# A change to a kernel

A Trainium2 kernel in Tile for eight cores. Each change is traced through the code before it is run; then its result is given, and at the end why.

## The inputs

From the reference program:

~~~python
kernel_name = 'mk_seq_preln_d1_jaxref_r8_4f601a'
_drawn_inputs = setup_float32
def setup_float32(seed: int=0):
    np.random.seed(seed)
    _w = jnp.asarray
    def _L0_attn_setup():
        import jax, jax.numpy as jnp
        import numpy as np
        DIM = 128
        B, T = (4, 512)
        CAP = 10.0
        EPS_N = 1e-06
        EPS_RMS = 1e-08
        def softcap(x, a=CAP):
            return a * jnp.tanh(x / a)
        key = jax.random.key(0)
        k1, k2 = jax.random.split(key)
        x = jax.random.normal(k1, (B, T, DIM), dtype=jnp.float32)
        W = jax.random.normal(k2, (DIM, 4 * DIM), dtype=jnp.float32) / np.sqrt(DIM)
        b = jnp.zeros((4 * DIM,), dtype=jnp.float32)
        input_bias = -jnp.ones((DIM,), dtype=jnp.float32)
        scale = jnp.ones((DIM,), dtype=jnp.float32)
        return {'x': x, 'W': W, 'b': b, 'input_bias': input_bias, 'scale': scale}
    _L0_attn_in = _L0_attn_setup()
    def _L0_ffn_setup():
        import jax, jax.numpy as jnp
        import numpy as np
        B, S, D, H, E, K, F = (1, 128, 128, 16, 8, 2, 512)
        def layernorm(x, g, b, eps=1e-05):
            m = x.mean(-1, keepdims=True)
            v = ((x - m) ** 2).mean(-1, keepdims=True)
            return (x - m) * jax.lax.rsqrt(v + eps) * g + b
        key = jax.random.key(0)
        ks = jax.random.split(key, 8)
        n = lambda k, shape, sc: jax.random.normal(k, shape, dtype=jnp.float32) * sc
        return {'x': n(ks[0], (B, S, D), 1.0), 'w_qkv': n(ks[1], (D, 3 * D), D ** (-0.5)), 'w_o': n(ks[2], (D, D), D ** (-0.5)), 'g1': jnp.ones((D,), jnp.float32), 'b1': jnp.zeros((D,), jnp.float32), 'wg': n(ks[3], (D, E), D ** (-0.5)), 'w1': n(ks[4], (E, D, F), D ** (-0.5)), 'bb1': jnp.zeros((E, F), jnp.float32), 'w2': n(ks[5], (E, F, D), F ** (-0.5)), 'bb2': jnp.zeros((E, D), jnp.float32), 'g2': jnp.ones((D,), jnp.float32), 'b2': jnp.zeros((D,), jnp.float32)}
    _L0_ffn_in = _L0_ffn_setup()
    _d = {'L0_attn_x': _L0_attn_in['x'], 'L0_attn_W': _L0_attn_in['W'], 'L0_attn_b': _L0_attn_in['b'], 'L0_attn_input_bias': _L0_attn_in['input_bias'], 'L0_attn_scale': _L0_attn_in['scale'], 'L0_ffn_w_qkv': _L0_ffn_in['w_qkv'], 'L0_ffn_w_o': _L0_ffn_in['w_o'], 'L0_ffn_g1': _L0_ffn_in['g1'], 'L0_ffn_b1': _L0_ffn_in['b1'], 'L0_ffn_wg': _L0_ffn_in['wg'], 'L0_ffn_w1': _L0_ffn_in['w1'], 'L0_ffn_bb1': _L0_ffn_in['bb1'], 'L0_ffn_w2': _L0_ffn_in['w2'], 'L0_ffn_bb2': _L0_ffn_in['bb2'], 'L0_ffn_g2': _L0_ffn_in['g2'], 'L0_ffn_b2': _L0_ffn_in['b2']}
    _x0 = _d['L0_attn_x']
    _d['L0_attn_x'] = jax.random.normal(jax.random.fold_in(jax.random.key(0), 1), (32, 256, 128), dtype=_x0.dtype)
    del _x0
    return _d
def setup_float32(seed=0):
    import zlib
    import numpy as np
    out = dict(_drawn_inputs(seed))
    spreads = {'L0_attn_b': (0.0, 0.1),
     'L0_attn_input_bias': (-1.0, 0.6),
     'L0_attn_scale': (1.0, 0.2),
     'L0_ffn_g1': (1.0, 0.2),
     'L0_ffn_b1': (0.0, 0.1),
     'L0_ffn_bb1': (0.0, 0.427),
     'L0_ffn_bb2': (0.0, 0.301),
     'L0_ffn_g2': (1.0, 0.2),
     'L0_ffn_b2': (0.0, 0.1)}
    factors = {}
    for name, (base, spread) in spreads.items():
        noise = np.random.default_rng([zlib.crc32(name.encode()), seed]).standard_normal(out[name].shape)
        drawn = base * np.exp(spread * noise) if base else spread * noise
        out[name] = jnp.asarray(drawn.astype(out[name].dtype))
    for name, factor in factors.items():
        out[name] = (out[name] * factor).astype(out[name].dtype)
    return out
def setup_inputs():
    return {k: jnp.asarray(v).astype(jnp.bfloat16) for k, v in setup_float32(0).items()}
~~~

## The kernel

This version passes the check below.

~~~python
import contextlib
from concourse import bass, mybir
from concourse.libnrt import PhysicalAddress, get_dma_mask_from_physical, logical_to_physical_core_id
from concourse.masks import make_identity
BF = mybir.dt.bfloat16
F32 = mybir.dt.float32
I32 = mybir.dt.int32
U32 = mybir.dt.uint32
ACT = mybir.ActivationFunctionType
OP = mybir.AluOpType
AX = mybir.AxisListType
LO, HI = 1e-30, 1e30
def input_shard_spec():
    return {"L0_attn_x": (("core_a", "core_b", "hbm"), None, None)}
def kernel(tc, ins, outs):
    nc = tc.nc
    x_d = ins["L0_attn_x"]
    out_d = outs[0]
    NB, S, D, E = 4, 256, 128, 8
    V, G, A, P, SY = nc.vector, nc.gpsimd, nc.scalar, nc.tensor, nc.sync
    def after(later, earlier):
        tc.add_manual_dep(later.ins, earlier.ins.name,
                          mybir.DependencyInfo(mybir.DependencyClass.NoSync, mybir.DependencyReason.DATA), reason="table order")
    es = contextlib.ExitStack()
    with es:
        cst = es.enter_context(tc.sbuf_pool(name="cst", bufs=1))
        wk = es.enter_context(tc.sbuf_pool(name="wk", bufs=2))
        per = es.enter_context(tc.sbuf_pool(name="per", bufs=1))
        front = es.enter_context(contextlib.ExitStack())
        front.enter_context(tc.block(name="front", schedule_with_timeline_sim=True))
        load_a = A.preload_act_table_set("natural_log_exp_and_others")
        x_n = per.tile([128, 8, D], BF, name="x_n")
        SY.dma_start(out=x_n[:, 0:2], in_=x_d[0].rearrange("(t p) d -> p t d", p=128))
        SY.dma_start(out=x_n[:, 2:4], in_=x_d[1].rearrange("(t p) d -> p t d", p=128))
        W = cst.tile([128, 512], BF, name="W")
        SY.dma_start(out=W[:], in_=ins["L0_attn_W"][:, :])
        SY.dma_start(out=x_n[:, 4:8], in_=x_d[2:4].rearrange("b (t p) d -> p (b t) d", p=128))
        rA = cst.tile([32, 128], BF, name="rA")
        G.memset(rA[:], 0.0)
        rB = cst.tile([64, 128], BF, name="rB")
        SY.dma_start(out=rA[1:5, :], in_=ins["L0_attn_b"][:].rearrange("(g d) -> g d", d=128))
        SY.dma_start(out=rA[0:1, :], in_=ins["L0_attn_input_bias"][:].unsqueeze(0))
        G.memset(rB[:], 0.0)
        SY.dma_start(out=rB[0:1, :], in_=ins["L0_attn_scale"][:].unsqueeze(0))
        SY.dma_start(out=rB[1:2, :], in_=ins["L0_ffn_g1"][:].unsqueeze(0))
        SY.dma_start(out=rB[2:3, :], in_=ins["L0_ffn_b1"][:].unsqueeze(0))
        SY.dma_start(out=rB[32:64, :], in_=ins["L0_ffn_bb1"][:, :].rearrange("e (c p) -> (e c) p", p=128))
        x_sb = per.tile([128, 8, D], BF, name="x_sb")
        SY.dma_start(out=x_sb[:].rearrange("p (b t) d -> p b (t d)", t=2), in_=x_d[:].rearrange("b (p t) d -> p b (t d)", t=2))
        wqkv = cst.tile([128, 384], BF, name="wqkv")
        SY.dma_start(out=wqkv[:], in_=ins["L0_ffn_w_qkv"][:, :])
        wo = cst.tile([128, 128], BF, name="wo")
        SY.dma_start(out=wo[:], in_=ins["L0_ffn_w_o"][:, :])
        wg = cst.tile([128, E], BF, name="wg")
        SY.dma_start(out=wg[:], in_=ins["L0_ffn_wg"][:, :])
        w1 = cst.tile([128, E, 512], BF, name="w1")
        w2 = cst.tile([128, E, 4, 128], BF, name="w2")
        for q in range(2):
            SY.dma_start(out=w1[:, 4 * q:4 * q + 4], in_=ins["L0_ffn_w1"][4 * q:4 * q + 4].rearrange("e d f -> d e f"))
            SY.dma_start(out=w2[:, 4 * q:4 * q + 4], in_=ins["L0_ffn_w2"][4 * q:4 * q + 4].rearrange("e (c f) d -> f e c d", f=128))
        bb2 = cst.tile([E, 128], BF, name="bb2")
        SY.dma_start(out=bb2[:], in_=ins["L0_ffn_bb2"][:, :])
        g2 = cst.tile([128, 128], BF, name="g2")
        SY.dma_start(out=g2[:], in_=ins["L0_ffn_g2"][:].partition_broadcast(128))
        b2 = cst.tile([128, 128], BF, name="b2")
        SY.dma_start(out=b2[:], in_=ins["L0_ffn_b2"][:].partition_broadcast(128))
        ident = cst.tile([128, 128], BF, name="ident")
        make_identity(nc, ident[:])
        mhalf = cst.tile([128, 8], F32, name="mhalf")
        G.memset(mhalf[:], -0.5)
        ebase = cst.tile([128, 4], F32, name="ebase")
        G.memset(ebase[:], 2.718281828459045)
        iota8 = cst.tile([128, E], I32, name="iota8")
        G.iota(iota8[:], pattern=[[1, E]], base=0, channel_multiplier=0)
        io8 = cst.tile([128, E], F32, name="io8")
        G.tensor_copy(out=io8[:], in_=iota8[:])
        ones1 = cst.tile([128, 1], BF, name="ones1")
        V.memset(ones1[:], 1.0)
        eps5 = cst.tile([128, 1], F32, name="eps5")
        V.memset(eps5[:], 1e-5)
        eps8 = cst.tile([128, 1], F32, name="eps8")
        V.memset(eps8[:], 1e-8)
        v9 = per.tile([128, 8, 16, 9], BF, name="v9")
        G.memset(v9[:], 1.0)
        hs = cst.tile([128, 2, 4], F32, name="hs")
        hm = cst.tile([128, 2, 4, 256], BF, name="hm")
        x1 = per.tile([128, 8, D], F32, name="x1")
        xn2 = per.tile([128, 8, D], BF, name="xn2")
        hT = per.tile([128, NB * S], BF, name="hT")
        wgt = per.tile([128, 8, E], F32, name="wgt")
        oN = per.tile([128, 8, D], BF, name="oN")
        acc = per.tile([128, 8, D], F32, name="acc")
        pcB = cst.tile([128, 64], F32, name="pcB")
        gb = cst.tile([128, 4], F32, name="gb")
        dscale = cst.tile([128, 128], BF, name="dscale")
        rd_all = per.tile([128, NB, 2, 16], F32, name="rd_all")
        GRP = ((0, 2), (2, 1), (3, 1))
        mine = [per.tile([128, 2 * n, D], BF, name="mine%d" % i) for i, (_, n) in enumerate(GRP)]
        every = [per.tile([128, 8, n, 2 * D], BF, name="every%d" % i) for i, (_, n) in enumerate(GRP)]
        ps = es.enter_context(tc.psum_pool(name="ps", bufs=2))
        ps1 = es.enter_context(tc.psum_pool(name="ps1", bufs=1))
        gates, lnx, last_g = [], [], [None]
        def stats(src, nm, aft=None):
            n = len(src)
            st = wk.tile([128, n, 6], F32, name=nm + "st")
            mv = wk.tile([128, n, 2], F32, name=nm + "mv")
            for t in range(n):
                i = V.bn_stats(out=st[:, t], in_=src[t])
                if aft is not None:
                    after(i, aft)
            for t in range(n):
                V.bn_aggr(out=mv[:, t], in_=st[:, t])
            return mv
        def rstd_pool(mv, nm):
            n = mv.shape[1]
            rs = wk.tile([128, n], F32, name=nm + "rs")
            ve = wk.tile([128, n], F32, name=nm + "ve")
            G.tensor_scalar(out=ve[:], in0=mv[:, :, 1], scalar1=1e-5, scalar2=1.0, op0=OP.add, op1=OP.mult)
            G.tensor_tensor(out=rs[:], in0=ve[:], in1=mhalf[:, 0:n], op=OP.pow)
            return rs
        def pow_act(src, power, eps, nm, scale=1.0, shape=(128, 2)):
            l = wk.tile(list(shape), F32, name=nm + "l")
            o = wk.tile(list(shape), F32, name=nm + "o")
            if eps is None:
                i = A.activation(out=l[:], in_=src, func=ACT.Ln, scale=scale)
            else:
                i = A.activation(out=l[:], in_=src, func=ACT.Ln, scale=scale, bias=eps[:, 0:1])
            j = A.activation(out=o[:], in_=l[:], func=ACT.Exp, scale=power)
            lnx.append((i, j))
            return o
        def col(ap, i):
            return ap[:, bass.ds(i, 1)].rearrange("p a d -> p (a d)")
        def unperm(ap):
            return ap.rearrange("d (t p) -> d p t", t=2)
        def tok(ap, t):
            return ap.rearrange("d (p t) -> d p t", t=2)[:, :, t]
        sg, h_v = {}, {}
        def ln1(b, mv, rs):
            xn = wk.tile([128, 2, D], BF, name="xn")
            for t in range(2):
                V.tensor_scalar(out=xn[:, t], in0=x_n[:, 2 * b + t], scalar1=mv[:, t, 0:1], scalar2=rs[:, t:t + 1], op0=OP.subtract, op1=OP.mult)
            xp = ps.tile([128, 256], BF, name="xp", tag="pa")
            for t in range(2):
                P.transpose(out=xp[:, t * 128:(t + 1) * 128], in_=xn[:, t], identity=ident[:])
            xnT = wk.tile([128, 256], BF, name="xnT")
            ev = V.tensor_copy(out=xnT[:], in_=xp[:])
            gA = ps.tile([128, 2, 256], F32, name="gA", tag="sc")
            gB = ps1.tile([128, 2, 256], F32, name="gB", tag=("nd", "pb")[b % 2])
            gp = {0: gA[:, 0], 1: gA[:, 1], 3: gB[:, 0], 2: gB[:, 1]}
            for g in (0, 1, 3, 2):
                P.matmul(gp[g], lhsT=W[:, g * 128:(g + 1) * 128], rhs=xnT[:], start=True, stop=True)
            r = []
            for g, s in ((0, 0.1), (1, 0.5), (3, 1.0), (2, 0.5)):
                o = wk.tile([128, 256], F32, name="g%d" % g, bufs=4)
                gates.append(A.activation(out=o[:], in_=gp[g], func=ACT.Tanh, scale=s, bias=gb[:, g:g + 1]))
                r.append(o)
                if g == 0:
                    Ei = wk.tile([128, 256], F32, name="Ei", bufs=4)
                    gates.append(A.activation(out=Ei[:], in_=o[:], func=ACT.Exp, scale=10.0))
                    r.append(Ei)
                elif g == 1:
                    F = wk.tile([128, 256], F32, name="F", bufs=4)
                    V.tensor_scalar(out=F[:], in0=o[:], scalar1=-0.5, scalar2=0.5, op0=OP.mult, op1=OP.add)
                    r.append(F)
            sg[b] = r
            return ev
        km_all = per.tile([128, NB, 4, 256], BF, name="km_all")
        qm_all = per.tile([128, NB, 4, 256], BF, name="qm_all")
        xT_all = per.tile([128, NB, 256], BF, name="xT_all")
        def pre_s(b):
            ti, Ei, tf, F, tz, to = sg[b]
            ET = wk.tile([128, 256], F32, name="ET", bufs=4)
            G.tensor_tensor(out=ET[:], in0=Ei[:], in1=tz[:], op=OP.mult)
            Mx = wk.tile([128, 256], F32, name="Mx")
            Nn = wk.tile([128, 256], F32, name="Nn", bufs=4)
            Cc = wk.tile([128, 256], F32, name="Cc")
            Co = wk.tile([128, 256], F32, name="Co", bufs=4)
            i0 = V.tensor_tensor_scan(out=Mx[:], data0=F[:], data1=Ei[:], initial=1.0, op0=OP.mult, op1=OP.max)
            i1 = V.tensor_tensor_scan(out=Nn[:], data0=F[:], data1=Ei[:], initial=0.0, op0=OP.mult, op1=OP.add)
            V.scalar_tensor_tensor(out=Nn[:], in0=Mx[:], scalar=1e-6, in1=Nn[:], op0=OP.mult, op1=OP.add)
            i2 = V.tensor_tensor_scan(out=Cc[:], data0=F[:], data1=ET[:], initial=0.0, op0=OP.mult, op1=OP.add)
            if b > 0:
                for i in (i0, i1, i2):
                    after(i, gate_v[min(b, 2)])
                og = wk.tile([128, 256], F32, name="og")
                A.activation(out=og[:], in_=to[:], func=ACT.Copy, scale=0.5, bias=0.5)
                G.tensor_tensor(out=Co[:], in0=og[:], in1=Cc[:], op=OP.mult)
                sg[b] += [Nn, Co]
                return
            V.scalar_tensor_tensor(out=Co[:], in0=to[:], scalar=1.0, in1=Cc[:], op0=OP.add, op1=OP.mult)
            rec = wk.tile([128, 256], F32, name="rec0", bufs=1)
            h = wk.tile([128, 256], BF, name="h")
            for q in range(2):
                z = slice(q * 128, (q + 1) * 128)
                V.reciprocal(out=rec[:, z], in_=Nn[:, z])
            for q in range(2):
                z = slice(q * 128, (q + 1) * 128)
                gate_v[1] = V.scalar_tensor_tensor(out=h[:, z], in0=Co[:, z], scalar=0.5, in1=rec[:, z], op0=OP.mult, op1=OP.mult)
            sg[b].append(h)
        gate_v = {}
        def pre_h(b):
            if b == 0:
                h = sg[b][-1]
            else:
                Nn, Co = sg[b][-2:]
                h = wk.tile([128, 256], BF, name="h")
                rec = pow_act(Nn[:], -1.0, None, "rn", shape=(128, 256))
                V.tensor_tensor(out=h[:], in0=Co[:], in1=rec[:], op=OP.mult)
            yield
            sq = wk.tile([128, 256], BF, name="sq")
            if b == 1:
                A.activation(out=sq[:], in_=h[:], func=ACT.Square)
            else:
                V.tensor_tensor(out=sq[:], in0=h[:], in1=h[:], op=OP.mult)
            hp = ps1.tile([128, 2, 136], F32, name="hp", tag="pb")
            for t in range(2):
                P.matmul(hp[:, t, 0:128], lhsT=tok(h[:], t), rhs=dscale[:], start=True, stop=True)
            for t in range(2):
                P.matmul(hp[:, t, 128:129], lhsT=tok(sq[:], t), rhs=ones1[:], start=True, stop=True)
            yield
            rinv = pow_act(hp[:, :, 128], -0.5, eps8, "ri", scale=1.0 / 128)
            for t in range(2):
                V.scalar_tensor_tensor(out=x1[:, 2 * b + t], in0=hp[:, t, 0:128], scalar=rinv[:, t:t + 1], in1=x_sb[:, 2 * b + t], op0=OP.mult, op1=OP.add)
        def pre_b(b):
            mv = stats([x1[:, 2 * b + t] for t in range(2)], "l2")
            rs = pow_act(mv[:, :, 1], -0.5, eps5, "l2r")
            for t in range(2):
                V.tensor_scalar(out=xn2[:, 2 * b + t], in0=x1[:, 2 * b + t], scalar1=mv[:, t, 0:1], scalar2=rs[:, t:t + 1], op0=OP.subtract, op1=OP.mult)
            yield
            xp2 = ps.tile([128, 256], BF, name="xp2", tag="pa")
            for t in range(2):
                P.transpose(out=xp2[:, t * 128:(t + 1) * 128], in_=xn2[:, 2 * b + t], identity=ident[:])
            xn2T = xT_all[:, b]
            V.tensor_copy(out=xn2T.rearrange("d (p t) -> d p t", t=2), in_=unperm(xp2[:]))
            qp = ps.tile([128, 256], F32, name="qp", tag="pa")
            kp = ps.tile([128, 256], F32, name="kp", tag="pa")
            for g, o in enumerate((qp, kp)):
                P.matmul(o[:], lhsT=wqkv[:, g * 128:(g + 1) * 128], rhs=xn2T, start=True, stop=True)
            vp = (ps1 if b == 0 else ps).tile([128, 2, 128], F32, name="vp", tag="nd" if b == 0 else "pa")
            for t in range(2):
                P.matmul(vp[:, t], lhsT=xn2T[:, t * 128:(t + 1) * 128], rhs=wqkv[:, 256:384], start=True, stop=True)
            qT = wk.tile([128, 256], BF, name="qT")
            V.tensor_copy(out=qT[:], in_=qp[:])
            for z in range(2):
                m = slice(2 * z, 2 * z + 2)
                i = V.tensor_tensor(out=qm_all[:, b, m], in0=hm[:, 0, m], in1=qT[:].unsqueeze(1).to_broadcast([128, 2, 256]), op=OP.mult)
            vo, vi = v9[:, 2 * b:2 * b + 2, :, 0:8], vp[:].rearrange("p t (h i) -> p t h i", i=8)
            if b == 0:
                gate_v[2] = i
                for j in range(4):
                    A.activation(out=km_all[:, b, j], in_=kp[:], func=ACT.Copy, scale=hs[:, 1, j:j + 1])
                    if j == 0:
                        A.activation(out=vo, in_=vi, func=ACT.Copy)
            else:
                kT = wk.tile([128, 256], BF, name="kT")
                A.activation(out=kT[:], in_=kp[:], func=ACT.Copy)
                V.tensor_tensor(out=km_all[:, b], in0=hm[:, 1], in1=kT[:].unsqueeze(1).to_broadcast([128, 4, 256]), op=OP.mult)
                yield
                V.tensor_copy(out=vo, in_=vi)
            yield
        def norm_o(o, rd, nd):
            V.reciprocal(out=rd, in_=nd[:, :, :, 8])
            V.tensor_tensor(out=o.rearrange("p t (h i) -> p t h i", i=8), in0=nd[:, :, :, 0:8],
                            in1=rd.unsqueeze(3).to_broadcast([128, 2, 16, 8]), op=OP.mult)
        def av(b, nd, hd, first, blocks):
            for lhsT, kt, qt in blocks:
                P.matmul(nd[:, qt, hd], lhsT=lhsT, rhs=v9[:, 2 * b + kt, hd], start=first, stop=False, skip_group_check=True)
                first = False
        def attn(b):
            qv, km = qm_all[:, b].rearrange("p m (t q) -> p t m q", t=2), km_all[:, b]
            nd = ps1.tile([128, 2, 16, 9], F32, name="nd")
            prev = None
            for u in range(9):
                if u < 8:
                    j, m = u // 2, 2 * (u % 2)
                    sc = ps.tile([128, 8, 128], F32, name="sc", tag="sc")
                    P.matmul(sc[:, 0:4], lhsT=km[:, j, 0:128], rhs=qv[:, :, m:m + 2], start=True, stop=True)
                    P.matmul(sc[:, 4:6], lhsT=km[:, j, 128:256], rhs=qv[:, 1, m:m + 2], start=True, stop=True)
                    pr = wk.tile([128, 3, 2, 128], BF, name="pr", bufs=6)
                    A.activation(out=pr[:], in_=sc[:, 0:6].rearrange("p (c h) q -> p c h q", h=2), func=ACT.Exp, scale=8 ** -0.5)
                    dv = pr[:, 0:3:2]
                    G.affine_select(out=dv, in_=dv, pattern=[[0, 2], [0, 2], [1, 128]], compare_op=OP.is_ge, fill=0.0, base=0, channel_multiplier=-1)
                    yield
                if u > 0:
                    for j in range(2):
                        av(b, nd, 2 * u - 2 + j, u == 1 and j == 0, ((prev[:, 0, j], 0, 0), (prev[:, 1, j], 0, 1), (prev[:, 2, j], 1, 1)))
                prev = pr
            norm_o(oN[:, 2 * b:2 * b + 2], rd_all[:, b], nd)
            yield
        def attn_exact(b):
            with tc.For_i(0, 4, 1) as m:
                nd = ps1.tile([128, 2, 4, 9], F32, name="nd")
                qx = wk.tile([128, 256], BF, name="qx", bufs=1)
                V.tensor_copy(out=qx[:].unsqueeze(1), in_=qm_all[:].rearrange("p b m q -> p (b m) q")[:, bass.ds(4 * b + m, 1)])
                kx = wk.tile([128, 4, 256], BF, name="kx", bufs=1)
                V.tensor_copy(out=kx[:].unsqueeze(1), in_=km_all[:, bass.ds(b, 1)])
                vx = wk.tile([128, 2, 4, 9], BF, name="vx", bufs=1)
                for j in range(4):
                    V.tensor_copy(out=vx[:, :, j], in_=v9[:, bass.ds(2 * b, 2)].rearrange("p t h i -> p t (h i)")[:, :, bass.ds(36 * j + 9 * m, 9)])
                for j in range(4):
                    for qt in range(2):
                        n = 128 * (qt + 1)
                        sc = ps.tile([128, 2, 512], F32, name="scx", tag="sc")
                        P.matmul(sc[:, 0, 0:n], lhsT=qx[:, qt * 128:qt * 128 + 128], rhs=kx[:, j, 0:n], start=True, stop=True)
                        sx = wk.tile([128, 256], F32, name="sx")
                        V.tensor_scalar_mul(sx[:, 0:n], sc[:, 0, 0:n], 8 ** -0.5)
                        G.affine_select(out=sx[:, 0:n], in_=sx[:, 0:n], pattern=[[-1, n]], compare_op=OP.is_ge, fill=-3.0e38, base=128 * qt, channel_multiplier=1)
                        nm = wk.tile([128, 1], F32, name="nm")
                        V.tensor_reduce(out=nm[:], in_=sx[:, 0:n], axis=AX.X, op=OP.max, negate=True)
                        px = wk.tile([128, 256], BF, name="px")
                        A.activation(out=px[:, 0:n], in_=sx[:, 0:n], func=ACT.Exp, bias=nm[:, 0:1])
                        tp = ps.tile([128, 256], BF, name="tp", tag="pa")
                        for kt in range(qt + 1):
                            P.transpose(out=tp[:, kt * 128:(kt + 1) * 128], in_=px[:, kt * 128:(kt + 1) * 128], identity=ident[:])
                        pt = wk.tile([128, 256], BF, name="ptx")
                        V.tensor_copy(out=pt[:, 0:n], in_=tp[:, 0:n])
                        for kt in range(qt + 1):
                            P.matmul(nd[:, qt, j], lhsT=pt[:, kt * 128:(kt + 1) * 128], rhs=vx[:, kt, j],
                                     start=(j == 0 and qt == 0), stop=False, skip_group_check=True)
                rdx = wk.tile([128, 2, 4], F32, name="rdx")
                V.reciprocal(out=rdx[:], in_=nd[:, :, :, 8])
                ox = wk.tile([128, 2, 4, 8], BF, name="ox")
                V.tensor_tensor(out=ox[:], in0=nd[:, :, :, 0:8], in1=rdx[:].unsqueeze(3).to_broadcast([128, 2, 4, 8]), op=OP.mult)
                for j in range(4):
                    V.tensor_copy(out=oN[:, bass.ds(2 * b, 2), bass.ds(32 * j + 8 * m, 8)], in_=ox[:, :, j])
        def post(b, tag="pb"):
            tp = ps1.tile([128, 256], BF, name="otp", tag=tag)
            for t in range(2):
                P.transpose(out=tp[:, t * 128:(t + 1) * 128], in_=col(oN, 2 * b + t), identity=ident[:])
            oT = wk.tile([128, 256], BF, name="oT")
            V.tensor_copy(out=oT[:], in_=tp[:])
            wp = ps1.tile([128, 2, 128], F32, name="wp", tag=tag)
            for t in range(2):
                P.matmul(wp[:, t], lhsT=tok(col(xT_all, b), t), rhs=ident[:], start=True, stop=False)
                P.matmul(wp[:, t], lhsT=tok(oT[:], t), rhs=wo[:], start=False, stop=True)
            yield
            mv = stats([wp[:, t] for t in range(2)], "l3")
            rs = rstd_pool(mv, "l3")
            zz = wk.tile([128, 2, D], BF, name="zz")
            for t in range(2):
                V.tensor_scalar(out=zz[:, t], in0=wp[:, t], scalar1=mv[:, t, 0:1], scalar2=rs[:, t:t + 1], op0=OP.subtract, op1=OP.mult)
            yield
            zp = ps1.tile([128, 256], BF, name="zp", tag=tag)
            for t in range(2):
                P.transpose(out=zp[:, t * 128:(t + 1) * 128], in_=zz[:, t], identity=ident[:])
            V.tensor_scalar(out=hT[:, bass.ds(b * 256, 256)], in0=zp[:], scalar1=pcB[:, 1:2], scalar2=pcB[:, 2:3], op0=OP.mult, op1=OP.add)
            yield
        def route(q, pool=None, tag="pb"):
            pool = pool or ps1
            lp = pool.tile([128, 4, E], F32, name="lp", tag=tag)
            for t in range(4):
                P.matmul(lp[:, t], lhsT=hT[:, bass.ds(q * 512 + t * 128, 128)], rhs=wg[:], start=True, stop=True)
            lg = wk.tile([128, 4, E], F32, name="lg")
            V.tensor_copy(out=lg[:], in_=lp[:])
            mx = wk.tile([128, 4, 8], F32, name="mx")
            ix = wk.tile([128, 4, 8], U32, name="ix")
            for t in range(4):
                V.max(out=mx[:, t], in_=lg[:, t])
            for t in range(4):
                V.max_index(out=ix[:, t], in_max=mx[:, t], in_values=lg[:, t])
            df = wk.tile([128, 4], F32, name="df")
            V.tensor_tensor(out=df[:], in0=mx[:, :, 1], in1=mx[:, :, 0], op=OP.subtract)
            ex = wk.tile([128, 4], F32, name="ex")
            G.tensor_tensor(out=ex[:], in0=ebase[:], in1=df[:], op=OP.pow)
            fx = wk.tile([128, 4, 2], F32, name="fx")
            V.tensor_copy(out=fx[:], in_=ix[:, :, 0:2])
            m1 = wk.tile([128, 4, E], F32, name="m1")
            m2 = wk.tile([128, 4, E], F32, name="m2")
            wv = wk.tile([128, 4, 2], F32, name="wv")
            iob = io8[:].unsqueeze(1).to_broadcast([128, 4, E])
            V.tensor_tensor(out=m1[:], in0=iob, in1=fx[:, :, 0:1].to_broadcast([128, 4, E]), op=OP.is_equal)
            V.tensor_tensor(out=m2[:], in0=iob, in1=fx[:, :, 1:2].to_broadcast([128, 4, E]), op=OP.is_equal)
            yield
            V.tensor_scalar_add(wv[:, :, 0], ex[:], 1.0)
            V.reciprocal(out=wv[:, :, 0], in_=wv[:, :, 0])
            V.tensor_tensor(out=wv[:, :, 1], in0=ex[:], in1=wv[:, :, 0], op=OP.mult)
            V.tensor_tensor(out=m1[:], in0=m1[:], in1=wv[:, :, 0:1].to_broadcast([128, 4, E]), op=OP.mult)
            V.tensor_tensor(out=m2[:], in0=m2[:], in1=wv[:, :, 1:2].to_broadcast([128, 4, E]), op=OP.mult)
            V.tensor_tensor(out=wgt[:, bass.ds(4 * q, 4)], in0=m1[:], in1=m2[:], op=OP.add)
            wbb = wk.tile([128, 4, E], BF, name="wbb")
            V.tensor_tensor(out=wbb[:], in0=m1[:], in1=m2[:], op=OP.add)
            wtp = pool.tile([E, 512], BF, name="wtp", tag=tag)
            for t in range(4):
                P.transpose(out=wtp[:, t * 128:(t + 1) * 128], in_=wbb[:, t], identity=ident[:])
            wgtT = wk.tile([E, 512], BF, name="wgtT")
            V.tensor_copy(out=wgtT[:], in_=wtp[:])
            yield
            ini = pool.tile([128, 4, 128], F32, name="ini", tag=tag)
            for t in range(4):
                P.matmul(ini[:, t], lhsT=hT[:, bass.ds(q * 512 + t * 128, 128)], rhs=ident[:], start=(t == 0), stop=False, skip_group_check=True)
            for t in range(4):
                P.matmul(ini[:, t], lhsT=wgtT[:, t * 128:(t + 1) * 128], rhs=bb2[:], start=False, stop=(t == 3), skip_group_check=True)
            V.tensor_copy(out=acc[:, bass.ds(4 * q, 4)], in_=ini[:])
            yield
        def moe(units):
            steps, k = [], 0
            for (t0, n, e) in units:
                for c in range(4):
                    steps.append((t0, n, e, c))
            h1s, yps = {}, {}
            def down(i):
                t0, n, e, c = steps[i]
                if c == 0:
                    ys = []
                    for g in range(0, n, 4):
                        tag = ytags[0]
                        ytags.append(ytags.pop(0))
                        pool = ps if tag == "pa" else ps1
                        ys.append(pool.tile([128, 4, 128], F32, name="yp", tag=tag))
                    yps[i // 4] = ys
                ys, h1 = yps[i // 4], h1s[i // 4]
                for t in range(n):
                    P.matmul(ys[t // 4][:, t % 4], lhsT=h1[:, c, t * 128:(t + 1) * 128], rhs=w2[:, e, c], start=(c == 0 and t % 4 == 0), stop=(c == 3), skip_group_check=True)
                if c == 3:
                    for t in range(n):
                        V.scalar_tensor_tensor(out=acc[:, t0 + t], in0=ys[t // 4][:, t % 4], scalar=wgt[:, t0 + t, e:e + 1], in1=acc[:, t0 + t], op0=OP.mult, op1=OP.add)
            LAG = 2
            hq = None
            for i, (t0, n, e, c) in enumerate(steps):
                w = n * 128
                per_bank = 1024 // w if w < 1024 else 1
                if c == 0:
                    h1s[i // 4] = wk.tile([128, 4, w], BF, name="h1_%d" % w, bufs=2 if w == 1024 else 3)
                o = (c % per_bank) * w
                if o == 0:
                    hq = ps.tile([128, 1024], F32, name="hq", tag="sc")
                    for k in range(per_bank):
                        for z in range(0, w, 512):
                            zz = min(512, w - z)
                            P.matmul(hq[:, k * w + z:k * w + z + zz], lhsT=w1[:, e, (c + k) * 128:(c + k + 1) * 128], rhs=hT[:, t0 * 128 + z:t0 * 128 + z + zz], start=True, stop=True)
                last_g[0] = A.activation(out=h1s[i // 4][:, c], in_=hq[:, o:o + w], func=ACT.Gelu_apprx_tanh, bias=pcB[:, 32 + 4 * e + c:33 + 4 * e + c])
                if i >= LAG:
                    down(i - LAG)
                if c == 3:
                    yield
            for i in range(len(steps) - LAG, len(steps)):
                down(i)
            yield
        def expert_again(e):
            w1e = wk.tile([128, 512], BF, name="w1e", bufs=1)
            V.tensor_copy(out=w1e[:].unsqueeze(1), in_=w1[:, bass.ds(e, 1)])
            w2e = wk.tile([128, 4, 128], BF, name="w2e", bufs=1)
            V.tensor_copy(out=w2e[:].unsqueeze(1), in_=w2[:, bass.ds(e, 1)])
            be = wk.tile([128, 4], F32, name="be", bufs=1)
            V.tensor_copy(out=be[:], in_=pcB[:, bass.ds(4 * e + 32, 4)])
            we = wk.tile([128, 4, 1], F32, name="we", bufs=1)
            V.tensor_copy(out=we[:], in_=wgt[:, 0:4, bass.ds(e, 1)])
            h1 = wk.tile([128, 4, 512], BF, name="h1_512", bufs=3)
            yp = ps.tile([128, 4, 128], F32, name="yp", tag="pa")
            for c in range(4):
                hq = ps.tile([128, 1024], F32, name="hq", tag="sc")
                P.matmul(hq[:, 0:512], lhsT=w1e[:, c * 128:(c + 1) * 128], rhs=hT[:, 0:512], start=True, stop=True)
                A.activation(out=h1[:, c], in_=hq[:, 0:512], func=ACT.Gelu_apprx_tanh, bias=be[:, c:c + 1])
                for t in range(4):
                    P.matmul(yp[:, t], lhsT=h1[:, c, t * 128:(t + 1) * 128], rhs=w2e[:, c], start=(c == 0 and t == 0), stop=(c == 3), skip_group_check=True)
            for t in range(4):
                V.scalar_tensor_tensor(out=acc[:, t], in0=yp[:, t], scalar=we[:, t], in1=acc[:, t], op0=OP.mult, op1=OP.add)
        def fin(g, last=False):
            b0, nb = GRP[g]
            ts = range(2 * b0, 2 * (b0 + nb))
            mv = stats([acc[:, t] for t in ts], "l4%d" % len(ts))
            if last:
                rs = pow_act(mv[:, :, 1], -0.5, eps5, "l4r", shape=(128, len(ts)))
            else:
                rs = rstd_pool(mv, "l4%d" % len(ts))
            u = wk.tile([128, len(ts), D], F32, name="u%d" % len(ts))
            for i, t in enumerate(ts):
                V.scalar_tensor_tensor(out=u[:, i], in0=acc[:, t], scalar=mv[:, i, 0:1], in1=g2[:], op0=OP.subtract, op1=OP.mult)
            for i, t in enumerate(ts):
                V.scalar_tensor_tensor(out=mine[g][:, i], in0=u[:, i], scalar=rs[:, i:i + 1], in1=x1[:, t], op0=OP.mult, op1=OP.add)
        def send(cc, g):
            sem = cc.sems[g]
            for arm in tc.SwitchCoreId([mybir.EngineType.Pool]):
                rank, node = arm.logical % 8, arm.node_id_4
                phys = [logical_to_physical_core_id(arm.logical - rank + r, node) for r in range(8)]
                dst = PhysicalAddress.from_phys(phys[0], node_id=node)
                masks = [get_dma_mask_from_physical(p_, phys[0]) for p_ in phys]
                cc.remote_dma(every[g][:, rank], mine[g][:].rearrange("p (b t) d -> p b (t d)", t=2),
                              remote_sem=sem, pid=dst.pnc, routing_id=dst.rid, dma_engine_mask=masks[rank])
                if rank == 0:
                    cc.wait_inc(sem, sum(bin(m).count("1") for m in masks), acquire=[every[g][:]])
        def store(g):
            b0, nb = GRP[g]
            for i in range(nb):
                SY.dma_start(out=out_d.rearrange("(r b) (p t) d -> b p r (t d)", b=4, t=2)[b0 + i], in_=every[g][:, :, i])
        def inter(main, *sides):
            sides = [s for s in sides if s is not None]
            for _ in main:
                for s in sides:
                    next(s, None)
            for s in sides:
                for _ in s:
                    pass
        def run(*gs):
            for g in gs:
                for _ in g:
                    pass
        def chain(*gs):
            for g in gs:
                yield from g
        mv0 = stats([x_n[:, t] for t in range(2)], "l1a")
        rs0 = pow_act(mv0[:, :, 1], -0.5, eps5, "l1a")
        mvs = {1: stats([x_n[:, 2 + t] for t in range(2)], "l11")}
        rss = {1: pow_act(mvs[1][:, :, 1], -0.5, eps5, "l1b")}
        load_s = A.preload_act_table_set("exp_and_others")
        for i, j in lnx:
            after(i, load_a)
            after(load_s, j)
        pt = ps.tile([128, 32], BF, name="pt", tag="pa")
        P.transpose(out=pt[:], in_=rA[:], identity=ident[0:32, 0:32])
        pcA = cst.tile([128, 8], F32, name="pcA")
        V.tensor_copy(out=pcA[:], in_=pt[:, 0:8])
        V.tensor_scalar(out=gb[:, 0:1], in0=pcA[:, 0:1], scalar1=pcA[:, 1:2], scalar2=0.1, op0=OP.add, op1=OP.mult)
        V.tensor_scalar_mul(gb[:, 1:3], pcA[:, 2:4], 0.5)
        V.tensor_copy(out=gb[:, 3:4], in_=pcA[:, 4:5])
        ln1(0, mv0, rs0)
        for b in range(2, 4):
            mvs[b] = stats([x_n[:, 2 * b + t] for t in range(2)], "l1%d" % b)
            rss[b] = rstd_pool(mvs[b], "l1%d" % b)
        for b in range(1, 4):
            ln1(b, mvs[b], rss[b])
        pre_s(0)
        pt2 = ps.tile([128, 64], BF, name="pt2", tag="pa")
        P.transpose(out=pt2[:], in_=rB[:], identity=ident[0:64, 0:64])
        V.tensor_copy(out=pcB[:], in_=pt2[:])
        V.tensor_scalar_mul(dscale[:], ident[:], pcB[:, 0:1])
        run(pre_h(0))
        for g_ in gates:
            after(g_, load_s)
        load6 = A.preload_act_table_set("natural_log_exp_and_others")
        for g_ in gates:
            after(load6, g_)
        V.tensor_reduce(out=hs[:, 0], in_=ident[:].rearrange("p (j m i) -> p m j i", j=4, m=4, i=8), axis=AX.XY, op=OP.add)
        V.tensor_reduce(out=hs[:, 1], in_=ident[:].rearrange("p (j i) -> p j i", j=4), axis=AX.X, op=OP.add)
        for i in range(2):
            V.tensor_copy(out=hm[:, i], in_=hs[:, i].unsqueeze(2).to_broadcast([128, 4, 256]))
        n_ = len(lnx)
        run(pre_b(0))
        pre_s(1)
        run(pre_h(1), pre_b(1))
        pre_s(2)
        run(pre_h(2))
        pre_s(3)
        run(attn(0))
        run(pre_b(2), pre_h(3))
        inter(attn(1), post(0))
        run(pre_b(3))
        inter(attn(2), chain(post(1), route(0, ps, "pa")))
        inter(attn(3), post(2))
        for i, j in lnx[n_:]:
            after(i, load6)
        EH = 4
        ytags = ["pa"]
        ok = wk.tile([128, 2], F32, name="ok")
        okb = wk.tile([128, 2], BF, name="okb")
        fp = ps.tile([1, 2], F32, name="fp", tag="pa")
        for i, bs in enumerate((range(0, 3), range(3, 4))):
            lim = wk.tile([128, 2], F32, name="lim")
            r_ = rd_all[:, bs[0]:bs[-1] + 1]
            V.tensor_reduce(out=lim[:, 0:1], in_=r_, axis=AX.XYZ, op=OP.max)
            V.tensor_reduce(out=lim[:, 1:2], in_=r_, axis=AX.XYZ, op=OP.min)
            V.tensor_scalar(out=ok[:, i:i + 1], in0=lim[:, 1:2], scalar1=LO, scalar2=1.0, op0=OP.is_ge, op1=OP.mult)
            V.scalar_tensor_tensor(out=okb[:, i:i + 1], in0=lim[:, 0:1], scalar=HI, in1=ok[:, i:i + 1], op0=OP.is_le, op1=OP.mult)
        P.matmul(fp[:], lhsT=ones1[:], rhs=okb[:], start=True, stop=True)
        flag = wk.tile([1, 1], I32, name="flag")
        fsb = wk.tile([1, 2], F32, name="fsb")
        V.tensor_copy(out=fsb[:], in_=fp[:])
        V.tensor_tensor(out=flag[:], in0=fsb[:, 0:1], in1=fsb[:, 1:2], op=OP.add)
        run(post(3, "nd"))
        run(moe([(0, 4, e) for e in range(EH)]))
        front.close()
        safe = nc.values_load(flag[0:1, 0:1], min_val=0, max_val=256)
        with tc.If(safe < 256):
            with tc.For_i(0, NB, 1) as b:
                attn_exact(b)
                run(post(b))
            run(route(0))
            with tc.For_i(0, EH, 1) as e:
                expert_again(e)
            A.preload_act_table_set("gelu_apprx_tanh_and_others")
        ytags[:] = ["pa", "nd", "pa", "pb"]
        W0 = E
        half1 = [e for e in range(E) if not EH <= e < W0]
        with tc.block(name="wide", schedule_with_timeline_sim=True):
            run(route(1))
            for t_ in every:
                G.memset(t_[:], 0.0)
            for q in range(2):
                G.tensor_tensor(out=x1[:, 4 * q:4 * q + 4], in0=x1[:, 4 * q:4 * q + 4], in1=b2[:].unsqueeze(1).to_broadcast([128, 4, 128]), op=OP.add)
            run(moe([(0, 8, e) for e in range(EH, W0)] + [(0, 4, e) for e in range(W0, E)]))
            fin(0)
        with tc.collective(replica_groups=[list(range(8))], shared_outs=[t_[:] for t_ in every], sems=3) as cc:
            send(cc, 0)
            store(0)
            run(moe([(4, 4, e) for e in half1[:-1]] + [(4, 2, half1[-1]), (6, 2, half1[-1])]))
            load_f = A.preload_act_table_set("natural_log_exp_and_others")
            after(load_f, last_g[0])
            fin(1)
            send(cc, 1)
            store(1)
            fin(2, last=True)
            after(lnx[-1][0], load_f)
            send(cc, 2)
            store(2)
~~~

## The check

Each version is built for the chip and then run in the instruction-level simulator with its race detector on. The run must end, and the outputs must be finite and agree with the reference within bounds. A version can fail by a data race, a semaphore race, a deadlock, NaN or inf, wrong values, a read of memory that it has not written, or a refusal by the build. The simulator fills memory that was never written with NaN and refuses most reads of bytes that still belong to an earlier tile. Tile gives a tile its slot at its first write; tiles of one tag take their slots in the order in which the code first writes them, while other ready work may be reordered; a deadlock over slots is found when the kernel is built. The race detector takes semaphore waits and drains, with what follows from them, as order. Queue order serves between TensorE's matmuls and transposes, except in the row-tile case below; on another engine it does not order a compute instruction's write after an earlier compute instruction's read, whatever the distance. It also counts as data races, when nothing orders them, two engines on one PSUM bank and 32-partition quadrant, reads included; two matmuls from different row tiles of one tiling mode into one bank and quadrant; and two Pool instructions in which different Q7 cores both read or both write the same 16 partitions, the cores being counted from each operand's start partition. A wait on an engine's compute instruction covers its earlier compute instructions. Most reads of SBUF or PSUM bytes last written under another tensor's name are refused, padding included.

## Change 1, to the kernel above

~~~diff
--- before.py
+++ after.py
@@ -392,7 +392,7 @@
                 P.matmul(ini[:, t], lhsT=wgtT[:, t * 128:(t + 1) * 128], rhs=bb2[:], start=False, stop=(t == 3), skip_group_check=True)
             V.tensor_copy(out=acc[:, bass.ds(4 * q, 4)], in_=ini[:])
             yield
-        def moe(units):
+        def moe(units, pre=False):
             steps, k = [], 0
             for (t0, n, e) in units:
                 for c in range(4):
@@ -414,23 +414,39 @@
                 if c == 3:
                     for t in range(n):
                         V.scalar_tensor_tensor(out=acc[:, t0 + t], in0=ys[t // 4][:, t % 4], scalar=wgt[:, t0 + t, e:e + 1], in1=acc[:, t0 + t], op0=OP.mult, op1=OP.add)
-            LAG = 2
-            hq = None
+            slots = []
             for i, (t0, n, e, c) in enumerate(steps):
                 w = n * 128
-                per_bank = 1024 // w if w < 1024 else 1
-                if c == 0:
-                    h1s[i // 4] = wk.tile([128, 4, w], BF, name="h1_%d" % w, bufs=2 if w == 1024 else 3)
-                o = (c % per_bank) * w
-                if o == 0:
-                    hq = ps.tile([128, 1024], F32, name="hq", tag="sc")
-                    for k in range(per_bank):
-                        for z in range(0, w, 512):
-                            zz = min(512, w - z)
-                            P.matmul(hq[:, k * w + z:k * w + z + zz], lhsT=w1[:, e, (c + k) * 128:(c + k + 1) * 128], rhs=hT[:, t0 * 128 + z:t0 * 128 + z + zz], start=True, stop=True)
-                last_g[0] = A.activation(out=h1s[i // 4][:, c], in_=hq[:, o:o + w], func=ACT.Gelu_apprx_tanh, bias=pcB[:, 32 + 4 * e + c:33 + 4 * e + c])
-                if i >= LAG:
-                    down(i - LAG)
+                if (c * w) % 1024 == 0:
+                    slots.append((t0, w, e, c, max(1, 1024 // w)))
+            hqs = []
+            def up(again=None):
+                k = len(hqs) if again is None else again
+                if k == len(slots):
+                    return
+                t0, w, e, c, m = slots[k]
+                if again is None:
+                    hqs.append(ps.tile([128, 1024], F32, name="hq", tag="sc"))
+                for j in range(m):
+                    for z in range(0, w, 512):
+                        zz = min(512, w - z)
+                        P.matmul(hqs[k][:, j * w + z:j * w + z + zz], lhsT=w1[:, e, (c + j) * 128:(c + j + 1) * 128], rhs=hT[:, t0 * 128 + z:t0 * 128 + z + zz], start=True, stop=True)
+            if pre:
+                up()
+                yield up
+            LAG = 2
+            i = 0
+            for k, (t0, w, e, c0, m) in enumerate(slots):
+                while len(hqs) < min(k + 2, len(slots)):
+                    up()
+                for j in range(m):
+                    c = c0 + j
+                    if c == 0:
+                        h1s[i // 4] = wk.tile([128, 4, w], BF, name="h1_%d" % w, bufs=2 if w == 1024 else 3)
+                    last_g[0] = A.activation(out=h1s[i // 4][:, c], in_=hqs[k][:, j * w:(j + 1) * w], func=ACT.Gelu_apprx_tanh, bias=pcB[:, 32 + 4 * e + c:33 + 4 * e + c])
+                    if i >= LAG:
+                        down(i - LAG)
+                    i += 1
                 if c == 3:
                     yield
             for i in range(len(steps) - LAG, len(steps)):
@@ -567,9 +583,15 @@
         V.tensor_copy(out=fsb[:], in_=fp[:])
         V.tensor_tensor(out=flag[:], in0=fsb[:, 0:1], in1=fsb[:, 1:2], op=OP.add)
         run(post(3, "nd"))
-        run(moe([(0, 4, e) for e in range(EH)]))
+        half1 = range(EH)
+        wide = moe([(0, 8, e) for e in range(EH, E)] + [(4, 4, e) for e in half1[:-1]] + [(4, 2, half1[-1]), (6, 2, half1[-1])], True)
+        narrow = moe([(0, 4, e) for e in range(EH)])
+        for _ in range(EH - 1):
+            next(narrow)
+        safe = nc.values_load(flag[0:1, 0:1], min_val=0, max_val=256)
+        run(narrow)
+        again = next(wide)
         front.close()
-        safe = nc.values_load(flag[0:1, 0:1], min_val=0, max_val=256)
         with tc.If(safe < 256):
             with tc.For_i(0, NB, 1) as b:
                 attn_exact(b)
@@ -577,22 +599,25 @@
             run(route(0))
             with tc.For_i(0, EH, 1) as e:
                 expert_again(e)
+            again(0)
             A.preload_act_table_set("gelu_apprx_tanh_and_others")
         ytags[:] = ["pa", "nd", "pa", "pb"]
-        W0 = E
-        half1 = [e for e in range(E) if not EH <= e < W0]
         with tc.block(name="wide", schedule_with_timeline_sim=True):
-            run(route(1))
+            r1 = route(1)
+            next(wide)
+            run(r1)
+            for q in range(2):
+                G.tensor_tensor(out=x1[:, 4 * q:4 * q + 4], in0=x1[:, 4 * q:4 * q + 4], in1=b2[:].unsqueeze(1).to_broadcast([128, 4, 128]), op=OP.add)
             for t_ in every:
                 G.memset(t_[:], 0.0)
-            for q in range(2):
-                G.tensor_tensor(out=x1[:, 4 * q:4 * q + 4], in0=x1[:, 4 * q:4 * q + 4], in1=b2[:].unsqueeze(1).to_broadcast([128, 4, 128]), op=OP.add)
-            run(moe([(0, 8, e) for e in range(EH, W0)] + [(0, 4, e) for e in range(W0, E)]))
+            for _ in range(E - EH - 1):
+                next(wide)
+        with tc.collective(replica_groups=[list(range(8))], shared_outs=[t_[:] for t_ in every], sems=3) as cc:
+            next(wide)
             fin(0)
-        with tc.collective(replica_groups=[list(range(8))], shared_outs=[t_[:] for t_ in every], sems=3) as cc:
             send(cc, 0)
             store(0)
-            run(moe([(4, 4, e) for e in half1[:-1]] + [(4, 2, half1[-1]), (6, 2, half1[-1])]))
+            run(wide)
             load_f = A.preload_act_table_set("natural_log_exp_and_others")
             after(load_f, last_g[0])
             fin(1)
~~~

### Trace

1. Hunks in order.
   - `moe` gains `pre`; its body becomes a `slots` list, an `up()` that fills `hqs[k]` (PSUM tag `sc`), an optional early `yield up`, and a loop that fills slot k+1 before reading slot k.
   - Front: `narrow` and `wide` generators are made, `values_load` moves into the front block, and `again = next(wide)` writes one `sc` tile before `front.close()`.
   - The `tc.If` body gains `again(0)`.
   - Block "wide": the first expert goes ahead of `route(1)`, and the x1 add goes ahead of the `every` memsets.
   - Collective: `next(wide)` and `fin(0)` move in, then `run(wide)`.

2. Slot list. `narrow` has units (0,4,e), so w=512. `(c * w) % 1024 == 0` holds for c=0 and 2, with m=2, giving 8 slots and 16 steps. `wide` has four units with w=1024 (slots at c=0,1,2,3, m=1), three with w=512 (two slots each), and two with w=256 (c=0 only, m=4). That is 16+6+2=24 slots and 36 steps. Each slot fills at most 1024 columns: for w=512, j*512+0..511; for w=1024, z=0 and 512; for w=256, j*256..+255. Every matmul stays within one 2 KiB bank. For w=256 two `start=True` groups share a bank, but each is a single matmul that nothing accumulates onto, so clearing the bits loses no data. The old code issued the same matmuls.

3. Can two-ahead filling block? At k=0 `while len(hqs) < min(k + 2, len(slots))` writes hq0 and hq1, the two `sc` slots. At k=1 hq2 needs hq0's slot, and hq0's readers are gelus already emitted at k=0. At k=23 the bound is min(25,24)=24, so nothing more is asked. No write waits on a read that comes later in program order. `h1_1024` keeps two slots: unit 6's first write needs unit 4's h1, last read by `down(3)`, emitted at i=5, before i=8.

4. Yields. After the inner loop `c` is c0+m-1: 3 once per unit at w=512, w=1024 and w=256. `narrow` therefore yields four times and once more at the end. `for _ in range(EH - 1)` takes three, then `run(narrow)` does unit 3, the last two `down` calls and the final yield. acc tiles 0..3 get experts 0..3, as before.

5. Early tile. `again = next(wide)` runs `up()`: t0=0, w=1024, e=4, c=0, reading `hT[:, 0:512]` and `hT[:, 512:1024]`. Is hT complete? post(0), post(1), post(2) were run by the `inter` calls and `run(post(3, "nd"))` precedes, so all 1024 columns have their writer. The tile is written after narrow's hq7 in tag order and takes hq6's slot, whose gelus precede it.

6. That tile stays live across the `If`. Does the branch starve? `sc` has two slots, so one is left for `scx` in `attn_exact` and `hq` in `expert_again`. Each `scx` is written by one matmul and read by `V.tensor_scalar_mul` before the next is needed; each `hq` there is read by one gelu. Neither holds two at once, so a single slot suffices, only slower. `tp` and `yp` use `pa`, while `post` and `route(0)` use `pb`, none of them held.

7. Stale data after the branch? `run(post(b))` rewrites hT, so hq0 from the front would be old. `again(0)` has k=0, skips the append, and rewrites both banks of `hqs[0]` with `start=True` from the new hT, after `expert_again` and before the table preload. If the branch is skipped, the front's contents stand. Both paths leave 1024 written columns under the same tile name. The early read of hT against post's later write is an ordinary dependence for which Tile generates semaphores.

8. `values_load` in the front. `flag` is written by `V.tensor_tensor(out=flag[:]...)` before `run(post(3, "nd"))`; nothing writes it later, and `safe` is used only in `tc.If`. The load has its producer ahead of it. How a scheduled block treats a register load is not among the printed lines; no conflict with an operand shows.

9. First `next(wide)` in block "wide": k=0..3, i=0..3, so `down(0)` and `down(1)` run. They open `yp` in `pa` and `nd`, and touch neither acc nor wgt. `run(r1)` then writes `wgt[:, 4:8]` and `acc[:, 4:8]` using `pb` for lp, wtp and ini. The open tiles do not hold `pb`. Unit 4's acc update is in `down(3)`, at i=5 in the next `next(wide)`, after route(1). So every acc and wgt read there has its writer earlier. Unit 5's second yp takes `pb` at `down(4)`, after ini is copied out.

10. Accumulating groups across route's matmuls: yp lies in banks of `pa` and `nd`, lp and ini in `pb`. The Trainium skill's PSUM page says `first_mm` clears only the bank containing the output, so route's starts cannot clear yp's bits. Each yp bank sees `start` only at c==0, t%4==0, and the other columns find clear bits and overwrite, then add.

11. Is acc complete at `fin(0)`? The block's three further `next(wide)` calls run units 5, 6, 7, i up to 15, so `down(13)` is the last. Expert 7's update is in `down(15)` and is missing when the block ends. Suspicion: `fin(0)` reads tiles 0..3 one expert short. In the collective `next(wide)` precedes it: unit (4,4,0), i=16..19, calling `down(14)`..`down(17)`. `down(15)` at i=17 adds expert 7 to acc 0..7. `fin(0)` reads `acc[:, t]` for t=0..3, which later units (t0 = 4 or 6) never touch. The lag is covered exactly.

12. The rest: `run(wide)` covers (4,4,1), (4,4,2), (4,2,3), (6,2,3) and `down(34)`, `down(35)`. Then `fin(1)` reads tiles 4,5 and `fin(2)` reads 6,7, with experts 0..3 from here and 4..7 from earlier. `last_g[0]` is the final gelu when `after(load_f, last_g[0])` is made. Tags run pa,nd / pa,pb / pa,nd / pa,pb / pa / nd / pa / pb / pa; each reuse follows a tile whose updates are already emitted.

13. x1 and `every`: both Pool jobs still precede the collective, so `every` is zeroed before any remote write, and `fin(0)` reads x1 after the b2 add. `mine[0]` is now written inside the collective before `send(cc, 0)`, the same pattern as `fin(1)` with `send(cc, 1)`, joined by `remote_dma` reading `mine[g]`. The three semaphores, masks and `wait_inc` counts are untouched. SBUF and PSUM tags keep their sizes and `bufs`.

14. Weighing. No certain fault was found. The riskiest new access is `fin(0)` reading acc in the middle of the lagged generator, closed by the collective's own `next(wide)`, which emits `down(15)`. Second is the PSUM tile held over the `If`, closed by `again(0)` and by one remaining `sc` slot being enough. What remains is the register load inside the scheduled block, where no printed line shows trouble. The forecast is a pass.

Verdict before the run: it passes the check (chance of passing: 83 in 100).

### Result

The version deadlocked.

~~~text
concourse.bass_interp.DeadlockException: Deadlock detected!
Tile scx_1356 (needed by I-1322, BassTileLoopBlock from kernel.py::596) is waiting for a slot of tag 'sc' of pool 'ps' (bufs=2); only 1 of that tag's slots is held (by hq_1318), but this control-flow block can't start until as many are free as its body uses.
If the tiles on a line above must be live at the same time, raise bufs= for their tag or give some of them another tag.
Core 0 deadlocked waiting for tile slot scx_1356 (space=PSUM, bytes=524288, tag=Some("sc_ps_181")) in instruction I-1322
Core 0, ins I-1528, InstMatmult from kernel.py::352 deadlocked waiting for instruction I-1526, InstTensorScalarPtr from kernel.py::346 to complete in instruction I-1528
Core 0, ins I-1528, InstMatmult from kernel.py::352 deadlocked waiting for instruction I-1524, InstMatmult from kernel.py::345 to start in instruction I-1528
Core 0, ins I-1529, InstMatmult from kernel.py::352 deadlocked waiting for instruction I-1526, InstTensorScalarPtr from kernel.py::346 to complete in instruction I-1529
Core 0, ins I-1529, InstMatmult from kernel.py::352 deadlocked waiting for instruction I-1528, InstMatmult from kernel.py::352 to start in instruction I-1529
Core 0, ins I-1529, InstMatmult from kernel.py::352 deadlocked waiting for instruction I-1524, InstMatmult from kernel.py::345 to start in instruction I-1529
Core 0, ins I-1530, InstMatmult from kernel.py::352 deadlocked waiting for instruction I-1529, InstMatmult from kernel.py::352 to start in instruction I-1530
Core 0, ins I-1531, Inst
~~~

## Trying a fix

The message says scx_1356, tag sc of pool ps (bufs=2), is needed by the loop block I-1322 at line 596, `with tc.For_i(0, NB, 1) as b:`. One slot is held by hq_1318. This control-flow block could start only when all the `sc` slots its body uses were free, here both. Its `scx` tiles could run on one, but that is not the entry rule. `again = next(wide)` set this off: that tile is read only after the `tc.If`. The lines for 345, 346 and 352 are `post` and `route` work queued behind; the rest is cut. A repair must keep sc out of the branch's loops. All eight PSUM banks are taken, so `scx` goes to pa. The expert loop's `hq` has the same slip and goes to pb; each needs only one bank.

~~~diff
--- before.py
+++ after.py
@@ -301,8 +301,8 @@
                     for qt in range(2):
                         n = 128 * (qt + 1)
-                        sc = ps.tile([128, 2, 512], F32, name="scx", tag="sc")
-                        P.matmul(sc[:, 0, 0:n], lhsT=qx[:, qt * 128:qt * 128 + 128], rhs=kx[:, j, 0:n], start=True, stop=True)
+                        sc = ps.tile([128, 256], F32, name="scx", tag="pa")
+                        P.matmul(sc[:, 0:n], lhsT=qx[:, qt * 128:qt * 128 + 128], rhs=kx[:, j, 0:n], start=True, stop=True)
                         sx = wk.tile([128, 256], F32, name="sx")
-                        V.tensor_scalar_mul(sx[:, 0:n], sc[:, 0, 0:n], 8 ** -0.5)
+                        V.tensor_scalar_mul(sx[:, 0:n], sc[:, 0:n], 8 ** -0.5)
                         G.affine_select(out=sx[:, 0:n], in_=sx[:, 0:n], pattern=[[-1, n]], compare_op=OP.is_ge, fill=-3.0e38, base=128 * qt, channel_multiplier=1)
                         nm = wk.tile([128, 1], F32, name="nm")
@@ -465,5 +465,5 @@
             yp = ps.tile([128, 4, 128], F32, name="yp", tag="pa")
             for c in range(4):
-                hq = ps.tile([128, 1024], F32, name="hq", tag="sc")
+                hq = ps1.tile([128, 512], F32, name="hq", tag="pb")
                 P.matmul(hq[:, 0:512], lhsT=w1e[:, c * 128:(c + 1) * 128], rhs=hT[:, 0:512], start=True, stop=True)
                 A.activation(out=h1[:, c], in_=hq[:, 0:512], func=ACT.Gelu_apprx_tanh, bias=be[:, c:c + 1])
~~~

No loop in the branch asks for sc any more, so the held tile cannot bar one from starting. Tags pa and pb hold nothing at the `If`: narrow's `yp` tiles are read out and `post(2)` is done. `scx` is consumed before `tp` is written, and `hq` takes at most 512 fp32 columns, one bank, so PSUM does not grow. The remaining risk is a fault the deadlock hid, in the prefilled tile rewritten by `again(0)` or in accumulators open across the block's end. Chance of passing: 80 in 100.

The patched version passed the check.

The pass confirms that the build now orders the loops beside the held `hqs[0]`. The patch cures the fault, and the prefill stays. That a repair "must keep sc out of the branch's loops" was stricter than the message: a loop whose body uses a single `sc` slot could start beside the held one. Moving `hq` was not tested alone, and the result does not say whether the inputs took the `If`; the patched version was not run on a chip. Given up, inside the branch: `hq` had two slots and has one, so the next fill waits for the gelu, and `scx` shares two slots with `tp`.

## Why change 1 failed

The rule that decides the case is the builder's, and the message states it for this loop: beside a held tile that its body does not use, a control-flow block starts only when as many slots of a tag are free as its body uses. That the tiles inside could have taken one slot in turn did not help. The body's need of two `sc` slots is inferred from the refusal with one of two held.

The holder could not be released first. `again(0)` rewrites it inside the branch, and the first gelu of block "wide" reads it afterwards, so its remaining uses lie behind the loop that waited for its slot.

Before the change no `sc` tile crossed the `If`: the front's `moe` finished before `front.close()`, and the next `moe` began after the branch, so both slots were free there. `again(0)` itself asks for no new slot, since it skips the append.

On a chip. The build stops while the instructions are being ordered, so no program exists and nothing reaches a chip.

The trace in hindsight. Step 6 went wrong. It reached the right place and asked whether the branch starves, then closed with "Neither holds two at once, so a single slot suffices, only slower." That assumed a loop body takes slots one at a time, as unrolled code does. Nothing printed supported that for `tc.For_i`; it was behaviour of the builder taken as known.

The printed code showed the risk: `scx` is created eight times per trip under `tag="sc"`, rotating over two slots, inside a loop that is one control-flow block, while `hqs[0]` is live on both sides of it. Step 14 ranked this place second and closed it with the same claim.

To carry over. When a change keeps a tile live across a Tile `If` or `For_i` whose body does not use it, count the slots of its tag that the block's body uses and require that many free besides the held one, even if the body's own tiles never need to overlap.
